# Order of the Vector engine's side jobs at the start of the second FFN instance: the second up-weight sums and the last late activation block

A Trainium2 kernel in raw Bass, reviewed for correctness before it was run.

## The reference

~~~python
import numpy as np
import jax
import jax.numpy as jnp
def _softmax(x, axis=-1):
    return jax.nn.softmax(x, axis=axis)
def _gelu(x):
    return jax.nn.gelu(x, approximate=True)
def _silu(x):
    return jax.nn.silu(x)
def _sigmoid(x):
    return jax.nn.sigmoid(x)
def _layernorm(x, axis=-1, eps=1e-05):
    m = jnp.mean(x, axis=axis, keepdims=True)
    v = jnp.var(x, axis=axis, keepdims=True)
    return (x - m) / jnp.sqrt(v + eps)
def _scatter_add(tgt, idx, src, axis=0):
    return tgt.at[idx].add(src)
def _segment_sum(src, seg, n):
    return jax.ops.segment_sum(src, seg, n)
kernel_name = 'mk_xattn_ffn_d1_seqx_r4_d72389'
def setup_inputs(seed: int=0):
    np.random.seed(seed)
    _w = jnp.asarray
    def _rec_inputs():
        import jax
        import jax.numpy as jnp
        _rk = jax.random.key(seed)
        x = -0.0003929 + 0.9999 * jax.random.normal(jax.random.fold_in(_rk, 1), (16, 128, 1024), jnp.float32)
        _lenS = 128 - jax.random.randint(jax.random.fold_in(_rk, 7), (16,), 0, max(1, 128 // 4) + 1, jnp.int32)
        _lenS2 = 128 - jax.random.randint(jax.random.fold_in(_rk, 8), (16,), 0, max(1, 128 // 4) + 1, jnp.int32)
        _ctx_1024P = jax.random.normal(jax.random.fold_in(_rk, 11), (16, 16, 256), jnp.float32)
        _ctx_1024c = jax.random.dirichlet(jax.random.fold_in(_rk, 511), 0.3 * jnp.ones((16,), jnp.float32), (16, 128))
        _ctx_1024t = jnp.einsum('bsk,bkd->bsd', _ctx_1024c, _ctx_1024P)
        _ctx_1024t = _ctx_1024t * jax.lax.rsqrt(jnp.mean(jnp.square(_ctx_1024t)) + 1e-12) * 0.953939
        ctx_1024 = -1.39393e-06 + 0.999914 * (_ctx_1024t + 0.3 * jax.random.normal(jax.random.fold_in(_rk, 611), (16, 128, 256), jnp.float32))
        return (x, ctx_1024)
    x, ctx_1024 = _rec_inputs()
    def _L0_xattn_setup():
        import jax, jax.numpy as jnp
        import numpy as np
        import math
        DIM_V = 128
        key = jax.random.key(seed)
        k1, k2, k3, k4, k5, k6 = jax.random.split(key, 6)
        B, C, N, M = (8, DIM_V, 1024, 256)
        pcd_up = jax.random.normal(k1, (B, C, N), dtype=jnp.float32)
        pcd_down = jax.random.normal(k2, (B, C, M), dtype=jnp.float32)
        s = 1.0 / math.sqrt(C)
        Wq = jax.random.normal(k3, (C, C), dtype=jnp.float32) * s
        Wk = jax.random.normal(k4, (C, C), dtype=jnp.float32) * s
        Wv = jax.random.normal(k5, (C, C), dtype=jnp.float32) * s
        Wskip = jax.random.normal(k6, (C, C), dtype=jnp.float32) * s
        return {'pcd_up': pcd_up, 'pcd_down': pcd_down, 'Wq': Wq, 'Wk': Wk, 'Wv': Wv, 'Wskip': Wskip}
    _L0_xattn_all = _L0_xattn_setup()
    _L0_xattn_in = {k: v for k, v in _L0_xattn_all.items() if k in ('Wq', 'Wk', 'Wv', 'Wskip')}
    del _L0_xattn_all
    def _L0_ffn_setup():
        import jax, jax.numpy as jnp
        import numpy as np
        GROUP = 64
        def dequantize(W_q, scale, zero):
            out, half = W_q.shape
            hi = W_q >> 4 & 15
            lo = W_q & 15
            w = jnp.stack([hi, lo], axis=-1).reshape(out, half * 2).astype(scale.dtype)
            w = w.reshape(out, -1, GROUP)
            w = (w - zero[:, :, None]) * scale[:, :, None]
            return w.reshape(out, half * 2)
        key = jax.random.key(seed)
        ks = jax.random.split(key, 10)
        hidden, inter = (1024, 2752)
        B, S = (4, 256)
        x = jax.random.normal(ks[0], (B, S, hidden), dtype=jnp.float32)
        gate_Wq = jax.random.randint(ks[1], (inter, hidden // 2), 0, 64, dtype=jnp.int32)
        up_Wq = jax.random.randint(ks[2], (inter, hidden // 2), 0, 64, dtype=jnp.int32)
        down_Wq = jax.random.randint(ks[3], (hidden, inter // 2), 0, 64, dtype=jnp.int32)
        gate_scale = jax.random.uniform(ks[4], (inter, hidden // GROUP)) * 0.01 + 0.0001
        gate_zero = jax.random.uniform(ks[5], (inter, hidden // GROUP)) * 15.0
        up_scale = jax.random.uniform(ks[6], (inter, hidden // GROUP)) * 0.01 + 0.0001
        up_zero = jax.random.uniform(ks[7], (inter, hidden // GROUP)) * 15.0
        down_scale = jax.random.uniform(ks[8], (hidden, inter // GROUP)) * 0.01 + 0.0001
        down_zero = jax.random.uniform(ks[9], (hidden, inter // GROUP)) * 15.0
        return {'x': x, 'gate_Wq': gate_Wq, 'up_Wq': up_Wq, 'down_Wq': down_Wq, 'gate_scale': gate_scale, 'gate_zero': gate_zero, 'up_scale': up_scale, 'up_zero': up_zero, 'down_scale': down_scale, 'down_zero': down_zero}
    _L0_ffn_all = _L0_ffn_setup()
    _L0_ffn_in = {k: v for k, v in _L0_ffn_all.items() if k in ('gate_Wq', 'up_Wq', 'down_Wq', 'gate_scale', 'gate_zero', 'up_scale', 'up_zero', 'down_scale', 'down_zero')}
    del _L0_ffn_all
    return {'x': x, 'ctx_1024': ctx_1024, 'L0_xattn_Wq': _L0_xattn_in['Wq'], 'L0_xattn_Wk': _L0_xattn_in['Wk'], 'L0_xattn_Wv': _L0_xattn_in['Wv'], 'L0_xattn_Wskip': _L0_xattn_in['Wskip'], 'L0_ffn_gate_Wq': _L0_ffn_in['gate_Wq'], 'L0_ffn_up_Wq': _L0_ffn_in['up_Wq'], 'L0_ffn_down_Wq': _L0_ffn_in['down_Wq'], 'L0_ffn_gate_scale': _L0_ffn_in['gate_scale'], 'L0_ffn_gate_zero': _L0_ffn_in['gate_zero'], 'L0_ffn_up_scale': _L0_ffn_in['up_scale'], 'L0_ffn_up_zero': _L0_ffn_in['up_zero'], 'L0_ffn_down_scale': _L0_ffn_in['down_scale'], 'L0_ffn_down_zero': _L0_ffn_in['down_zero']}
def reference(x, ctx_1024, L0_xattn_Wq, L0_xattn_Wk, L0_xattn_Wv, L0_xattn_Wskip, L0_ffn_gate_Wq, L0_ffn_up_Wq, L0_ffn_down_Wq, L0_ffn_gate_scale, L0_ffn_gate_zero, L0_ffn_up_scale, L0_ffn_up_zero, L0_ffn_down_scale, L0_ffn_down_zero):
    import jax
    import jax.numpy as jnp
    def _L0_xattn_ref(pcd_up, pcd_down, Wq, Wk, Wv, Wskip):
        import jax, jax.numpy as jnp
        import numpy as np
        import math
        DIM_V = 128
        q = jnp.einsum('oc,bcn->bon', Wq, pcd_up)
        k = jnp.einsum('oc,bcm->bom', Wk, pcd_down)
        v = jnp.einsum('oc,bcm->bom', Wv, pcd_down)
        C = q.shape[1]
        scale = jnp.sqrt(jnp.asarray(C, dtype=q.dtype))
        energy = jnp.einsum('bcn,bcm->bnm', q, k) / scale
        attention = jax.nn.softmax(energy, axis=-1)
        x = jnp.einsum('bnm,bcm->bcn', attention, v)
        skip = jnp.einsum('oc,bcn->bon', Wskip, pcd_up)
        return skip + x
    def _L0_ffn_ref(x, gate_Wq, up_Wq, down_Wq, gate_scale, gate_zero, up_scale, up_zero, down_scale, down_zero):
        import jax, jax.numpy as jnp
        import numpy as np
        GROUP = 64
        def dequantize(W_q, scale, zero):
            out, half = W_q.shape
            hi = W_q >> 4 & 15
            lo = W_q & 15
            w = jnp.stack([hi, lo], axis=-1).reshape(out, half * 2).astype(scale.dtype)
            w = w.reshape(out, -1, GROUP)
            w = (w - zero[:, :, None]) * scale[:, :, None]
            return w.reshape(out, half * 2)
        Wg = dequantize(gate_Wq, gate_scale, gate_zero)
        Wu = dequantize(up_Wq, up_scale, up_zero)
        Wd = dequantize(down_Wq, down_scale, down_zero)
        g = jnp.einsum('bsh,ih->bsi', x, Wg)
        u = jnp.einsum('bsh,ih->bsi', x, Wu)
        h = jax.nn.silu(g) * u
        return jnp.einsum('bsi,hi->bsh', h, Wd)
    x = x + _L0_xattn_ref(_layernorm(x, axis=-1), ctx_1024, L0_xattn_Wq, L0_xattn_Wk, L0_xattn_Wv, L0_xattn_Wskip)
    x = x + _L0_ffn_ref(_layernorm(x, axis=-1), L0_ffn_gate_Wq, L0_ffn_up_Wq, L0_ffn_down_Wq, L0_ffn_gate_scale, L0_ffn_gate_zero, L0_ffn_up_scale, L0_ffn_up_zero, L0_ffn_down_scale, L0_ffn_down_zero)
    return x
_drawn_inputs = setup_inputs
def setup_inputs(seed=0):
    import zlib
    import numpy as np
    out = dict(_drawn_inputs(seed))
    spreads = {}
    factors = {}
    for name, (base, spread) in spreads.items():
        noise = np.random.default_rng([zlib.crc32(name.encode()), seed]).standard_normal(out[name].shape)
        drawn = base * np.exp(spread * noise) if base else spread * noise
        out[name] = jnp.asarray(drawn.astype(out[name].dtype))
    for name, factor in factors.items():
        out[name] = (out[name] * factor).astype(out[name].dtype)
    return out
~~~

## The kernel before

This version deadlocked:

~~~text
DeadlockException: Deadlock detected!
simulate(): machine quiescent with 21 timeline(s) still parked — deadlock:
  core 0 I-191: parked on SemWait { wait: SyncWait { sync_type: semaphore, id: 154, ant_name: Some("s_weight_lo"), wait_mode: sem_ge_imm, wait_value: Some(8), wait_reg: None }, receive_overhead_ns: 0 }
  core 0 I-2259: parked on SemWait { wait: SyncWait { sync_type: semaphore, id: 162, ant_name: Some("s_m1"), wait_mode: sem_ge_imm, wait_value: Some(2), wait_reg: None }, receive_overhead_ns: 12 }
  core 0 I-4574: parked on SemWait { wait: SyncWait { sync_type: semaphore, id: 152, ant_name: Some("s_comb"), wait_mode: sem_ge_imm, wait_value: Some(7), wait_reg: None }, receive_overhead_ns: 8 }
  core 0 I-4576: parked on DeviceAcquire { device: Engine { engine: Activation, component: WAIT_STAGE }, role: OTHER, parts: DeviceParts { mask: 65535, mode: 0 } }
  core 0 I-4578: parked on DeviceAcquire { device: Engine { engine: Activation, component: WAIT_STAGE }, role: OTHER, parts: DeviceParts { mask: 65535, mode: 0 } }
  core 0 I-4580: parked on DeviceAcquire { device: Engine { engine: Activation, component: WAIT_STAGE }, role: OTHER, parts: DeviceParts { mask: 65535, mode: 0 } }
  core 0 I-4582: parked on DeviceAcquire { device: Engine { engine: Activation, component: WAIT_STAGE }, role: OTHER, parts: DeviceParts { mask: 65535, mode: 0 } }
[cut]
~~~

Parts that the change does not touch are left out, as marked.

~~~python
from contextlib import ExitStack
import numpy as np
import concourse.bass as bass
from concourse import mybir
F32 = mybir.dt.float32
F16 = mybir.dt.float16
BF16 = mybir.dt.bfloat16
I32 = mybir.dt.int32
ALU = mybir.AluOpType
ACT = mybir.ActivationFunctionType
X_AXIS = mybir.AxisListType.X
P = 128
B, C, N = 16, 128, 1024
M = 256
INTER = 2752
GROUP = 64
EPS = 1e-5
NT = N // P
NTH = NT // 2
H = N // 2
TOK = B * C
J = N // 256
PAIRS = INTER // 256
HALF = P // 2
WARM_UP = 10
EARLY = 1
JW = 1024
QG = P // (GROUP // 2)
NOUT = 512
W11, W12, W22, S2, S3, S4, S1 = range(7)
X11, X21, X22, T1, T2, T3, T4 = range(7)
NOP = 7
GROUPS = 2
QUADS = 4
GT = TOK // GROUPS
XROWS = 5
STAGES = 4
# ... lines 38 to 46 left out
STEPS = B + 1
LATE = [(6, T3), (6, T4), (7, X21), (7, X22), (7, T1), (7, T2), (7, T3), (7, T4)]
UNITS = [u for i in range(STEPS) for u in units_of_step(i)] + LATE
NTH_UNIT = {u: n for n, u in enumerate(UNITS)}
UNITS_BEFORE = [sum(len(units_of_step(j)) for j in range(i)) for i in range(STEPS + 1)]
def build(nc, x, ctx_in, att_weights, packed, grids, scales, zeros, out):
    ctx = ExitStack()
    with ctx:
        def sb(name, shape, dt):
            return ctx.enter_context(nc.sbuf_tensor(name, shape, dt))
        def sem(name):
            return ctx.enter_context(nc.semaphore(name))
# ... lines 59 to 102 left out
        ps = ctx.enter_context(nc.psum_tensor("ps", [P, 8, 512], F32))
# ... lines 104 to 570 left out
        def _(act):
# ... lines 572 to 747 left out
            def first_second_up(at):
                if at == 4:
                    plain_hi(2, 1)
                if at == 5:
                    block_hi(LATE[6])
            def second_up_and_down(p):
                def work(at):
                    if at == 0:
# ... lines 756 to 769 left out
            instance(0, 0, 0, nothing, late_blocks, first_second_up)
            instance(1, 1, 0, end_of(0, 0, 0), last_block, second_up_and_down(0))
            instance(2, 2, 0, end_of(1, 1, 0), nothing, nothing)
            for n in range(XROWS):
                act.wait_ge(s_store[n], 16 * len(range(n, B, XROWS)))
            instance(3, 3, 0, end_of(2, 2, 0), first_tiles(0), next_up(0))
            def pair(p, body):
                done = 2 * B * (p - 1)
                instance(4 * p, 0, done + 8, end_of(4 * p - 1, 3, 0), middle_tiles(p - 1), second_up(p))
                instance(4 * p + 1, 1, done + 24, end_of(4 * p, 0, done + 16), last_tiles(p - 1),
                         second_up_and_down(p))
                if body:
                    instance(4 * p + 2, 2, done + 32, end_of(4 * p + 1, 1, done + 32), nothing, nothing)
# ... lines 783 to 833 left out
        def _(dve):
# ... lines 835 to 930 left out
                    dve.wait_ge(s_res, 2 * (i - 1) + 2)
                    row_stats(1, i - 1)
                if a:
                    inverse_total(i, 1)
            q_int, r_int, d_int = quant[:, :], raw[:, :], raw_d[:, :]
            q, r, rd = (t.bitcast(F32) for t in (q_int, r_int, d_int))
            q0, q1, r0_, r1 = q[:, 0:512], q[:, 512:1024], r[:, 0:512], r[:, 512:1024]
            def w_half(e, wp, first, n):
                return w_gu[e][:, wp, first:first + n, :].rearrange("p o n -> p (o n)")
            def nibbles(src, nibble):
                dve.tensor_scalar(q_int, src, 4, 15, ALU.logical_shift_right, ALU.bitwise_and).then_inc(s_nibble, 1)
                dve.tensor_scalar(src, src, 15, None, ALU.bitwise_and).then_inc(s_nibble, 1)
            def minus_zero(t_int, n, cols=slice(0, JW)):
                dve.wait_ge(s_nibble, n)
                dve.tensor_tensor(t_int.bitcast(F32)[:, cols], t_int[:, cols], grid[:, 1, cols],
                                  ALU.subtract).then_inc(s_minus_zero, 1)
            def times_scale(t, n, power, cols=slice(0, JW)):
                dve.wait_ge(s_minus_zero, n)
                dve.scalar_tensor_tensor(out=t[:, cols], in0=t[:, cols], scalar=pow2[:, power:power + 1],
                                         in1=grid[:, 0, cols], op0=ALU.mult, op1=ALU.mult).then_inc(s_weight, 1)
            def lo_of(dst, src, hi, n):
                dve.wait_ge(s_weight_hi, n)
                dve.tensor_tensor(dst, src, hi, ALU.subtract).then_inc(s_weight_lo, 1)
            def plain_lo(e, hi):
                lo_of(w_half(e, 1, W11, 1), q0, w_half(e, 0, W11, 1), hi + 1)
                lo_of(w_half(e, 1, W12, 2), r, w_half(e, 0, W12, 2), hi + 2)
            def first_sums():
                dve.tensor_tensor(r1, q1, r1, ALU.add).then_inc(s_comb, 1)
                dve.tensor_tensor(q1, q0, q1, ALU.subtract).then_inc(s_comb, 1)
            def second_sums(comb):
                dve.wait_ge(s_comb, comb + 1)
                dve.tensor_tensor(q0, r1, q0, ALU.subtract).then_inc(s_comb, 1)
                dve.wait_ge(s_comb, comb + 3)
                dve.tensor_tensor(r0_, r0_, q0, ALU.subtract).then_inc(s_comb, 1)
            def mixed_lo(e, hi):
                lo_of(w_half(e, 1, S2, 2), q, w_half(e, 0, S2, 2), hi + 3)
                lo_of(w_half(e, 1, S4, 2), r, w_half(e, 0, S4, 2), hi + 4)
            for b in range(2):
                x_arrived(b)
                row_stats(0, b)
                normalize(0, b)
            def first_raw():
                dve.wait_ge(s_raw_in, 16)
                nibbles(r_int, 0)
            def first_minus(nib):
                dve.wait_ge(s_grid_in, 16 * QG)
                minus_zero((q_int, r_int)[nib], nib + 1)
            first_job = {
                2: powers_of_two,
                4: first_raw,
                5: lambda: first_minus(0),
                6: lambda: first_minus(1),
                7: lambda: times_scale(q, 1, 6),
                8: lambda: times_scale(r, 2, 6),
                11: lambda: plain_lo(0, 0),
                12: first_sums,
                13: lambda: second_sums(0),
                14: lambda: mixed_lo(0, 0),
            }
            step(0)
            extremes()
            for i in range(1, STEPS):
                step(i, first_job.get(i))
            def bank(idx, k):
                return ps[:, 3 * (idx % 2) + k, :]
            def u1_out(n, idx):
                dve.wait_ge(s_p6, n + 1)
                dve.wait_ge(s_m1, n + 1)
                dve.tensor_tensor(u1[:, idx % 2, :], bank(idx, 1), m1s[:, idx % 2, :], ALU.add).then_inc(s_u1, 1)
            def u2_out(n, idx):
                dve.wait_ge(s_p7, n + 1)
                dve.tensor_tensor(u2[:, idx % 2, :], bank(idx, 1), m1s[:, idx % 2, :], ALU.add).then_inc(s_u2, 1)
            def c22_out(n, idx):
                dve.wait_ge(s_p5, n + 1)
                dve.wait_ge(s_u2, n + 1)
                dve.tensor_tensor(u2[:, idx % 2, :], bank(idx, 2), u2[:, idx % 2, :], ALU.add).then_inc(s_c22, 1)
            def c21_out(n, idx):
                dve.wait_ge(s_p4, n + 1)
                dve.tensor_tensor(m1s[:, idx % 2, :], bank(idx, 1), m1s[:, idx % 2, :], ALU.add).then_inc(s_c21, 1)
            def c12_out(n, idx):
                dve.wait_ge(s_p3, n + 1)
                dve.tensor_tensor(u1[:, idx % 2, :], bank(idx, 2), u1[:, idx % 2, :], ALU.add).then_inc(s_c12, 1)
            def h0_out(n, idx):
                a = act_h[:, idx % 2, :]
                dve.wait_ge(s_c21, n + 1)
                dve.wait_ge(s_silu0, n + 1)
                dve.scalar_tensor_tensor(out=a, in0=m1s[:, idx % 2, :], scalar=pow2[:, 9:10], in1=a,
                                         op0=ALU.mult, op1=ALU.mult).then_inc(s_h0, 1)
            def h1_out(n, idx):
                a = u1[:, idx % 2, :]
                dve.wait_ge(s_silu1, n + 1)
                dve.scalar_tensor_tensor(out=a, in0=u2[:, idx % 2, :], scalar=pow2[:, 9:10], in1=a,
                                         op0=ALU.mult, op1=ALU.mult).then_inc(s_h1, 1)
            def lo0(n, idx):
                e, g = idx // 2, idx % 2
                cols = slice(GT * g, GT * g + 512)
                dve.wait_ge(s_hi0, n + 1)
                dve.tensor_tensor(h_lo[:, e, cols], act_h[:, idx % 2, :], h_hi[:, e, cols], ALU.subtract
                                  ).then_inc(s_lo0, 1)
            def lo1(n, idx):
                e, g = idx // 2, idx % 2
                cols = slice(GT * g + 512, GT * g + 1024)
                dve.wait_ge(s_hi1, n + 1)
                dve.tensor_tensor(h_lo[:, e, cols], u1[:, idx % 2, :], h_hi[:, e, cols], ALU.subtract
                                  ).then_inc(s_lo1, 1)
            def instance(n, idx, before, work):
                work(0)
                before(0)
                u1_out(n, idx)
                before(1)
                work(1)
                u2_out(n, idx)
                work(2)
                c22_out(n, idx)
                work(3)
                c21_out(n, idx)
                h0_out(n, idx)
                work(4)
                c12_out(n, idx)
                lo0(n, idx)
                work(5)
            def nothing(at):
                pass
            def end_of(n, idx):
                def before(at):
                    if at == 0:
                        h1_out(n, idx)
                    else:
                        lo1(n, idx)
                return before
            def second_up(p):
                def work(at):
                    if at == 1:
                        dve.wait_ge(s_raw_in, 32 * p + 32)
                        nibbles(r_int, 6 * p + 2)
                    if at == 2:
                        dve.wait_ge(s_grid_in, 16 * QG * (3 * p + 2))
                        minus_zero(q_int, 6 * p + 3)
                        minus_zero(r_int, 6 * p + 4)
                    if at == 3:
                        times_scale(q, 6 * p + 3, 6)
                        times_scale(r, 6 * p + 4, 6)
                    if at == 5:
                        plain_lo(1, 10 * p + 4)
                return work
            def second_up_and_down(p):
                def work(at):
                    if at == 0:
                        first_sums()
                        second_sums(8 * p + 4)
                    if at == 1:
                        mixed_lo(1, 10 * p + 4)
                    if at == 2:
                        dve.wait_ge(s_raw_d_in, 16 * p + 16)
                        nibbles(d_int, 6 * p + 4)
                    if at == 3:
                        dve.wait_ge(s_grid_in, 16 * QG * (3 * p + 3))
                        minus_zero(q_int, 6 * p + 5)
                        minus_zero(d_int, 6 * p + 6)
                    if at == 4:
                        times_scale(q, 6 * p + 5, 7)
                    if at == 5:
                        times_scale(rd, 6 * p + 6, 7)
                return work
            def down_and_next_up(p):
                def work(at):
                    if at == 1:
                        for nib, src in enumerate((q, rd)):
                            lo_of(w_d[:, 1, nib, :], src, w_d[:, 0, nib, :], 10 * p + 9 + nib)
                    if at == 2:
                        dve.wait_ge(s_raw_in, 32 * p + 48)
                        nibbles(r_int, 6 * p + 6)
                    if at == 3:
                        dve.wait_ge(s_grid_in, 16 * QG * (3 * p + 4))
                        minus_zero(q_int, 6 * p + 7)
                        minus_zero(r_int, 6 * p + 8)
                    if at == 4:
                        times_scale(q, 6 * p + 7, 6)
                    if at == 5:
                        times_scale(r, 6 * p + 8, 6)
                return work
            def next_up(p):
                def work(at):
                    if at == 1:
                        plain_lo(0, 10 * p + 10)
                    if at == 2:
                        first_sums()
                    if at == 3:
                        second_sums(8 * p + 8)
                    if at == 5:
                        mixed_lo(0, 10 * p + 10)
                return work
            def first_instance(at):
                block_lo(LATE[at + (at > 1)])
                if at == 1:
                    block_lo(LATE[2])
                second_up(0)(at)
                if at == 4:
                    dve.wait_ge(s_mixed, 4 * (B // 2))
            def second_instance(at):
                if at == 0:
                    block_lo(LATE[7])
                second_up_and_down(0)(at)
            normalize(1, B - 1)
            instance(0, 0, nothing, first_instance)
            instance(1, 1, end_of(0, 0), second_instance)
            instance(2, 2, end_of(1, 1), down_and_next_up(0))
            instance(3, 3, end_of(2, 2), next_up(0))
            with nc.Fori(1, PAIRS, 1, engines=[dve.engine], hint_back_edge=True) as p:
                instance(4 * p, 0, end_of(4 * p - 1, 3), second_up(p))
                instance(4 * p + 1, 1, end_of(4 * p, 0), second_up_and_down(p))
                instance(4 * p + 2, 2, end_of(4 * p + 1, 1), down_and_next_up(p))
                instance(4 * p + 3, 3, end_of(4 * p + 2, 2), next_up(p))
            n0 = 4 * PAIRS
            def y_weights(at):
                if at == 1:
                    dve.wait_ge(s_raw_in, 32 * PAIRS + 32)
                    nibbles(r_int, 6 * PAIRS + 2)
                if at == 2:
                    dve.wait_ge(s_grid_in, 16 * QG * (3 * PAIRS + 2))
                    minus_zero(q_int, 6 * PAIRS + 3, slice(0, 512))
                    minus_zero(r_int, 6 * PAIRS + 4, slice(0, 512))
                if at == 3:
                    times_scale(q, 6 * PAIRS + 3, 6, slice(0, 512))
                    times_scale(r, 6 * PAIRS + 4, 6, slice(0, 512))
                if at == 5:
                    lo_of(w_half(1, 1, W11, 1), q0, w_half(1, 0, W11, 1), 10 * PAIRS + 5)
                    lo_of(w_half(1, 1, W12, 1), r0_, w_half(1, 0, W12, 1), 10 * PAIRS + 6)
            def last_nibbles(y):
                dve.wait_ge(s_raw_d_in, 16 * (PAIRS + 1 + y))
                size = P // 4 if y else P // 2
                for lo in range(0, P, 2 * size):
                    dve.tensor_scalar(q_int[lo:lo + size, :], d_int[lo:lo + size, :], 4, 15,
                                      ALU.logical_shift_right, ALU.bitwise_and)
                    nibble = dve.tensor_scalar(q_int[lo + size:lo + 2 * size, :],
                                               d_int[lo + size:lo + 2 * size, :], 15, None, ALU.bitwise_and)
                nibble.then_inc(s_nibble, 1)
            def last_weights(y):
                dve.wait_ge(s_grid_in, 16 * QG * (3 * PAIRS + 3 + y))
                minus_zero(q_int, 6 * PAIRS + 5 + y)
                times_scale(q, 6 * PAIRS + 5 + y, 7)
            def last_lo(y):
                dve.wait_ge(s_weight_hi, 10 * PAIRS + 7 + y)
                rows = slice(HALF, P) if y else slice(0, P)
                lo = w_d[rows, 0, 1, :] if y else w_d[rows, 1, 0, :]
                dve.tensor_tensor(lo, q[rows, :], w_d[rows, 0, y, :], ALU.subtract).then_inc(s_weight_lo, 1)
            def x_down(at):
                if at == 2:
                    last_nibbles(0)
                if at == 3:
                    last_weights(0)
            def y_h(at):
                a = act_h[0:HALF, at % 2, :]
                dve.wait_ge(s_ysilu, at + 1)
                dve.scalar_tensor_tensor(out=a, in0=ps[HALF:P, at, :], scalar=pow2[HALF:P, 9:10], in1=a,
                                         op0=ALU.mult, op1=ALU.mult).then_inc(s_yh, 1)
            def y_lo(at):
                cols = slice(512 * at, 512 * at + 512)
                dve.wait_ge(s_yhi, at + 1)
                dve.tensor_tensor(h_lo[0:HALF, 1, cols], act_h[0:HALF, at % 2, :], h_hi[0:HALF, 1, cols],
                                  ALU.subtract).then_inc(s_ylo, 1)
            instance(n0, 0, end_of(n0 - 1, 3), y_weights)
            instance(n0 + 1, 1, end_of(n0, 0), x_down)
            last_lo(0)
            h1_out(n0 + 1, 1)
            dve.wait_ge(s_down, 2 * B * PAIRS)
            dve.memset(h_all[HALF:P, 3072:4096], 0.0)
            last_nibbles(1)
            y_h(0)
            lo1(n0 + 1, 1)
            last_weights(1)
            y_lo(0)
            last_lo(1)
            for at in range(1, 4):
                y_h(at)
                y_lo(at)
def kernel(x, ctx_1024, L0_xattn_Wq, L0_xattn_Wk, L0_xattn_Wv, L0_xattn_Wskip, L0_ffn_gate_Wq, L0_ffn_up_Wq,
           L0_ffn_down_Wq, L0_ffn_gate_scale, L0_ffn_gate_zero, L0_ffn_up_scale, L0_ffn_up_zero,
           L0_ffn_down_scale, L0_ffn_down_zero):
    import concourse.bacc as bacc
    from concourse.bass_utils import run_bass_kernel_spmd
    cut = PAIRS * 256
    cut_y = cut + P
    def gate_up_layout(gate, up, rows):
        a = np.stack([np.asarray(gate), np.asarray(up)])
        a = a.reshape(2, INTER, J, rows)
        full = a[:, :cut].reshape(2, PAIRS, P, 2, J, rows).transpose(1, 3, 5, 0, 4, 2)
        tile_x = a[:, cut:cut_y].reshape(2, P // 2, 2, J, rows).transpose(4, 0, 3, 2, 1)
        tile_y = a[:, cut_y:].reshape(2, P // 4, 2, J, rows).transpose(4, 3, 0, 2, 1).reshape(rows, 1, J, P)
        tile_y = np.concatenate([tile_y, np.zeros_like(tile_y)], axis=1)
        return full.reshape(PAIRS, 2, rows, JW), tile_x.reshape(1, rows, JW), tile_y.reshape(1, rows, JW)
    def down_layout(a, rows):
        a = np.asarray(a).T
        x0, y0 = PAIRS * rows, PAIRS * rows + rows // 2
        return a[:x0].reshape(PAIRS, 1, rows, N), np.tile(a[x0:y0], (2, 1))[None], np.tile(a[y0:], (4, 1))[None]
    def jobs(gate, up, down, rows):
        pairs_gu, x_gu, y_gu = gate_up_layout(gate, up, rows)
        pairs_d, x_d, y_d = down_layout(down, rows)
        pairs = np.concatenate([pairs_gu, pairs_d], axis=1).reshape(3 * PAIRS, rows, JW)
        return np.concatenate([pairs, x_gu, y_gu, x_d, y_d])
    packed = jobs(L0_ffn_gate_Wq, L0_ffn_up_Wq, L0_ffn_down_Wq, P)
    grids = np.stack([jobs(L0_ffn_gate_scale, L0_ffn_up_scale, L0_ffn_down_scale, QG),
                      jobs(L0_ffn_gate_zero, L0_ffn_up_zero, L0_ffn_down_zero, QG)], axis=2)
    arrays = {
        "x": np.asarray(x),
        "ctx": np.asarray(ctx_1024),
        "att_weights": np.stack([np.asarray(L0_xattn_Wq), np.asarray(L0_xattn_Wk), np.asarray(L0_xattn_Wv).T,
                                 np.asarray(L0_xattn_Wskip).T], axis=1),
        "packed": packed,
        "grids": grids,
        "scales": np.stack([np.asarray(a).reshape(P, -1) for a in
                            (L0_ffn_gate_scale, L0_ffn_up_scale, L0_ffn_down_scale)]),
        "zeros": np.stack([np.asarray(a).reshape(P, -1) for a in
                           (L0_ffn_gate_zero, L0_ffn_up_zero, L0_ffn_down_zero)]),
    }
    arrays = {k: np.ascontiguousarray(a) for k, a in arrays.items()}
    nc = bacc.Bacc("TRN2", target_bir_lowering=False, num_devices=1, dynamic_dma_scratch_size=4096)
    args = [nc.dram_tensor(k, a.shape, mybir.dt.from_np(a.dtype), kind="ExternalInput").ap()
            for k, a in arrays.items()]
    out = nc.dram_tensor("out", (B, C, N), F32, kind="ExternalOutput").ap()
    build(nc, *args, out)
    r = run_bass_kernel_spmd(nc, [arrays], core_ids=[0])
    return r.results[0]["out"]
~~~

## The change

The Vector engine interleaves its product evacuations with two side jobs: preparing the next Strassen-style weight combinations, and finishing the last activation blocks left over from the attention phase. The change makes the second instance issue the weight sums first and the low part of `LATE[7]` afterwards. ScalarE, which rounds the combined weights and then the last block, then gets the sums before the Vector engine waits for the last block. Arithmetic, buffers and semaphore totals stay as they were.

~~~diff
--- before.py
+++ after.py
@@ -1127,11 +1127,11 @@
                 second_up(0)(at)
                 if at == 4:
                     dve.wait_ge(s_mixed, 4 * (B // 2))
             def second_instance(at):
+                second_up_and_down(0)(at)
                 if at == 0:
                     block_lo(LATE[7])
-                second_up_and_down(0)(at)
             normalize(1, B - 1)
             instance(0, 0, nothing, first_instance)
             instance(1, 1, end_of(0, 0), second_instance)
             instance(2, 2, end_of(1, 1), down_and_next_up(0))
~~~

## The check

The check is the build for the chip, then a run in the instruction-level simulator with its race detector on. The run must end, and the outputs must be finite and agree with the reference within bounds. The ways it can end:

A. it passes
B. a data race: two accesses to the same memory (SBUF, PSUM or DRAM) that nothing orders, a PSUM bank conflict among them
C. a semaphore race: a wait that different increments can meet, or an increment or clear that is not ordered with a wait and can change what the wait sees
D. deadlock or hang: instructions wait on each other for ever, whether the build finds the cycle, the simulator stops, or the run times out
E. NaN or inf turns up in an output or on the way
F. wrong values: finite, but they differ from the reference by more than the check allows
G. a read of memory that was never written or still holds another tile's data, or an access out of bounds
H. the build refuses the kernel: no space, an operand or instruction that the hardware rules do not allow, or a check of the builder such as low-precision accumulation
I. the chip stops the program with an error

## The review, before the run

**The old cycle.** ScalarE was parked on `s_comb` >= 7. Step jobs 12 and 13 raise `s_comb` to 4. The next four increments come from `first_sums()` and `second_sums(8 * p + 4)` with p = 0, in `second_up_and_down(0)(0)`. The third of these, `dve.tensor_tensor(q0, r1, q0, ALU.subtract)`, brings the count to 7.

In the old order `block_lo(LATE[7])` stood in front of all four. The dump cuts off the Vector engine's wait. The best fit is that it waited there for the high half of `LATE[7]`, which ScalarE's `last_block` makes in the same instance after its mixed-weight work.

The other two shown waits follow from this. `s_m1` >= 2 needs ScalarE to evacuate instance 1. `s_weight_lo` >= 8 needs 2 + 2 + 2 from the earlier low parts plus 2 from `mixed_lo(1, 4)` at `at == 1`.

**The new order.** The sums now run first.
- `first_sums` has no wait and takes `s_comb` to 6.
- `second_sums(4)` waits for 5, increments to 7, waits for 7 and increments to 8. Every wait is met by an earlier instruction of the same queue.
- ScalarE's wait for 7 can therefore be met without any ScalarE progress, so the shown cycle is cut.
- The swap cannot add a cycle, because it only puts self-contained work in front of `block_lo(LATE[7])`.

**Can another cycle remain?** This is the least trusted place, because the bodies of ScalarE's `instance` and `last_block` are left out. After `block_lo(LATE[7])` the Vector engine issues `h1_out(0, 0)`, `u1_out(1, 1)` and `lo1(0, 0)`. ScalarE must therefore reach the high half of `LATE[7]` before it needs `s_h1` >= 1 or `s_u1` >= 2. If `last_block` runs at position 0, beside the weight work, this holds. If it runs behind the rounding of h1, the two engines stop again. ScalarE's other likely need, `s_c12` >= 1, was met in instance 0. Other trips do not use this function.

**Races on q and r.** `first_sums` writes `r1` and `q1` while the plain parts were read from `q0` and `r`.
- The ScalarE readers are done: `plain_lo(1, 4)` waits for `s_weight_hi` 5 and 6.
- The Vector engine's own reads come earlier in its queue.
- The Trainium skill's "VectorE: DVE Perf Modes" warns that a same-engine read-after-write needs a semaphore. The reads here depend on `times_scale` results that ScalarE already consumed before raising `s_weight_hi`. `second_sums` has its own waits.
- In the loop, `second_up(p)(5)` is followed directly by `second_up_and_down(p)(0)`, so the new adjacency is the one already used for p = 1 to 9.

**Races on the late block.** The move does not cross `lo0(0, 0)`, `h1_out` or `lo1`, so its order against the visible h and u buffer writes is unchanged. The Vector queue passes `s_mixed` >= 32 at `at == 4` of instance 0, in front of both the old and the new place. `LATE` blocks are still finished in order 0 to 7, so a consumer that counts units sees the same unit at each count.

**Counts after the change.**
- `s_weight_hi`: pair 0 uses 1 to 10, and `plain_lo(0, 10 * p + 10)` continues at 11.
- `s_comb`: 8 per pair, `8 * p + 4` and `8 * p + 8`, leaving 84 after p = 9.
- `s_nibble`: bases 2, 4 and 6 agree with two increments per job.
- `s_weight_lo`: still reaches 8 only after `mixed_lo(1, 4)`, so the raw reload stays behind the last read.

**Values, shapes, memory, build.** No operand, shape, dtype or access pattern changes. The block and the sums work on different data, so numerics stay as written. No PSUM bank is touched by the sums. The previous version built and simulated as far as instance 1, so a build refusal is unlikely. The later loop and tail have not been shown running with the late blocks, which leaves some risk of a race or wrong values there.

Chances: A 0.63, B 0.10, C 0.03, D 0.15, E 0.01, F 0.05, G 0.01, H 0.01, I 0.01.

Forecast: A.

## The result

The version failed with a data race.

~~~text
RaceCondition: Single-core race (core 0)
WRITE(raw) without proper synchronization with prior op READ(raw) which is DVE instruction #390, but this WRITE is only synchronized with DVE instructions through #385.
Prior Instruction I-5905 : DVE TensorTensor wait:S[s_weight_hi]>=6 out=[dt.float16@w_gu1_set+4096:[[7168, 128], [1, 1024]]] in=[dt.float32@raw_set:[[1024, 128], [1, 1024]], dt.float16@w_gu1_set+512:[[7168, 128], [1, 1024]]] op=AluOpType.subtract  update:S[s_weight_lo]++1
Current Instruction I-5906 : DVE TensorTensor out=[dt.float32@raw_set+512:[[1024, 128], [1, 512]]] in=[dt.float32@quant_set+512:[[1024, 128], [1, 512]], dt.float32@raw_set+512:[[1024, 128], [1, 512]]] op=AluOpType.add  update:S[s_comb]++1
~~~

## The repair

A later version passed the same check. Against the failing version:

~~~diff
--- before.py
+++ after.py
@@ -931,40 +931,43 @@
                     dve.wait_ge(s_res, 2 * (i - 1) + 2)
                     row_stats(1, i - 1)
                 if a:
                     inverse_total(i, 1)
             q_int, r_int, d_int = quant[:, :], raw[:, :], raw_d[:, :]
             q, r, rd = (t.bitcast(F32) for t in (q_int, r_int, d_int))
             q0, q1, r0_, r1 = q[:, 0:512], q[:, 512:1024], r[:, 0:512], r[:, 512:1024]
             def w_half(e, wp, first, n):
                 return w_gu[e][:, wp, first:first + n, :].rearrange("p o n -> p (o n)")
-            def nibbles(src, nibble):
+            def nibbles(src, lo):
+                wait(dve, s_weight_lo, lo)
                 dve.tensor_scalar(q_int, src, 4, 15, ALU.logical_shift_right, ALU.bitwise_and).then_inc(s_nibble, 1)
                 dve.tensor_scalar(src, src, 15, None, ALU.bitwise_and).then_inc(s_nibble, 1)
             def minus_zero(t_int, n, cols=slice(0, JW)):
                 dve.wait_ge(s_nibble, n)
                 dve.tensor_tensor(t_int.bitcast(F32)[:, cols], t_int[:, cols], grid[:, 1, cols],
                                   ALU.subtract).then_inc(s_minus_zero, 1)
             def times_scale(t, n, power, cols=slice(0, JW)):
                 dve.wait_ge(s_minus_zero, n)
                 dve.scalar_tensor_tensor(out=t[:, cols], in0=t[:, cols], scalar=pow2[:, power:power + 1],
                                          in1=grid[:, 0, cols], op0=ALU.mult, op1=ALU.mult).then_inc(s_weight, 1)
             def lo_of(dst, src, hi, n):
                 dve.wait_ge(s_weight_hi, n)
                 dve.tensor_tensor(dst, src, hi, ALU.subtract).then_inc(s_weight_lo, 1)
             def plain_lo(e, hi):
                 lo_of(w_half(e, 1, W11, 1), q0, w_half(e, 0, W11, 1), hi + 1)
                 lo_of(w_half(e, 1, W12, 2), r, w_half(e, 0, W12, 2), hi + 2)
-            def first_sums():
+            def first_sums(lo, comb):
+                dve.wait_ge(s_weight_lo, lo + 2)
                 dve.tensor_tensor(r1, q1, r1, ALU.add).then_inc(s_comb, 1)
+                dve.wait_ge(s_comb, comb + 1)
                 dve.tensor_tensor(q1, q0, q1, ALU.subtract).then_inc(s_comb, 1)
             def second_sums(comb):
-                dve.wait_ge(s_comb, comb + 1)
+                dve.wait_ge(s_comb, comb + 2)
                 dve.tensor_tensor(q0, r1, q0, ALU.subtract).then_inc(s_comb, 1)
                 dve.wait_ge(s_comb, comb + 3)
                 dve.tensor_tensor(r0_, r0_, q0, ALU.subtract).then_inc(s_comb, 1)
             def mixed_lo(e, hi):
                 lo_of(w_half(e, 1, S2, 2), q, w_half(e, 0, S2, 2), hi + 3)
                 lo_of(w_half(e, 1, S4, 2), r, w_half(e, 0, S4, 2), hi + 4)
             for b in range(2):
                 x_arrived(b)
                 row_stats(0, b)
@@ -977,19 +980,19 @@
                 minus_zero((q_int, r_int)[nib], nib + 1)
             first_job = {
                 2: powers_of_two,
                 4: first_raw,
                 5: lambda: first_minus(0),
                 6: lambda: first_minus(1),
                 7: lambda: times_scale(q, 1, 6),
                 8: lambda: times_scale(r, 2, 6),
                 11: lambda: plain_lo(0, 0),
-                12: first_sums,
+                12: lambda: first_sums(0, 0),
                 13: lambda: second_sums(0),
                 14: lambda: mixed_lo(0, 0),
             }
             step(0)
             extremes()
             for i in range(1, STEPS):
                 step(i, first_job.get(i))
             def bank(idx, k):
                 return ps[:, 3 * (idx % 2) + k, :]
@@ -1056,71 +1059,71 @@
                     if at == 0:
                         h1_out(n, idx)
                     else:
                         lo1(n, idx)
                 return before
             def second_up(p):
                 def work(at):
                     if at == 1:
                         dve.wait_ge(s_raw_in, 32 * p + 32)
-                        nibbles(r_int, 6 * p + 2)
+                        nibbles(r_int, 10 * p + 4)
                     if at == 2:
                         dve.wait_ge(s_grid_in, 16 * QG * (3 * p + 2))
                         minus_zero(q_int, 6 * p + 3)
                         minus_zero(r_int, 6 * p + 4)
                     if at == 3:
                         times_scale(q, 6 * p + 3, 6)
                         times_scale(r, 6 * p + 4, 6)
                     if at == 5:
                         plain_lo(1, 10 * p + 4)
                 return work
             def second_up_and_down(p):
                 def work(at):
                     if at == 0:
-                        first_sums()
+                        first_sums(10 * p + 4, 8 * p + 4)
                         second_sums(8 * p + 4)
                     if at == 1:
                         mixed_lo(1, 10 * p + 4)
                     if at == 2:
                         dve.wait_ge(s_raw_d_in, 16 * p + 16)
-                        nibbles(d_int, 6 * p + 4)
+                        nibbles(d_int, 10 * p + 8)
                     if at == 3:
                         dve.wait_ge(s_grid_in, 16 * QG * (3 * p + 3))
                         minus_zero(q_int, 6 * p + 5)
                         minus_zero(d_int, 6 * p + 6)
                     if at == 4:
                         times_scale(q, 6 * p + 5, 7)
                     if at == 5:
                         times_scale(rd, 6 * p + 6, 7)
                 return work
             def down_and_next_up(p):
                 def work(at):
                     if at == 1:
                         for nib, src in enumerate((q, rd)):
                             lo_of(w_d[:, 1, nib, :], src, w_d[:, 0, nib, :], 10 * p + 9 + nib)
                     if at == 2:
                         dve.wait_ge(s_raw_in, 32 * p + 48)
-                        nibbles(r_int, 6 * p + 6)
+                        nibbles(r_int, 10 * p + 10)
                     if at == 3:
                         dve.wait_ge(s_grid_in, 16 * QG * (3 * p + 4))
                         minus_zero(q_int, 6 * p + 7)
                         minus_zero(r_int, 6 * p + 8)
                     if at == 4:
                         times_scale(q, 6 * p + 7, 6)
                     if at == 5:
                         times_scale(r, 6 * p + 8, 6)
                 return work
             def next_up(p):
                 def work(at):
                     if at == 1:
                         plain_lo(0, 10 * p + 10)
                     if at == 2:
-                        first_sums()
+                        first_sums(10 * p + 10, 8 * p + 8)
                     if at == 3:
                         second_sums(8 * p + 8)
                     if at == 5:
                         mixed_lo(0, 10 * p + 10)
                 return work
             def first_instance(at):
                 block_lo(LATE[at + (at > 1)])
                 if at == 1:
                     block_lo(LATE[2])
@@ -1139,30 +1142,31 @@
             with nc.Fori(1, PAIRS, 1, engines=[dve.engine], hint_back_edge=True) as p:
                 instance(4 * p, 0, end_of(4 * p - 1, 3), second_up(p))
                 instance(4 * p + 1, 1, end_of(4 * p, 0), second_up_and_down(p))
                 instance(4 * p + 2, 2, end_of(4 * p + 1, 1), down_and_next_up(p))
                 instance(4 * p + 3, 3, end_of(4 * p + 2, 2), next_up(p))
             n0 = 4 * PAIRS
             def y_weights(at):
                 if at == 1:
                     dve.wait_ge(s_raw_in, 32 * PAIRS + 32)
-                    nibbles(r_int, 6 * PAIRS + 2)
+                    nibbles(r_int, 10 * PAIRS + 4)
                 if at == 2:
                     dve.wait_ge(s_grid_in, 16 * QG * (3 * PAIRS + 2))
                     minus_zero(q_int, 6 * PAIRS + 3, slice(0, 512))
                     minus_zero(r_int, 6 * PAIRS + 4, slice(0, 512))
                 if at == 3:
                     times_scale(q, 6 * PAIRS + 3, 6, slice(0, 512))
                     times_scale(r, 6 * PAIRS + 4, 6, slice(0, 512))
                 if at == 5:
                     lo_of(w_half(1, 1, W11, 1), q0, w_half(1, 0, W11, 1), 10 * PAIRS + 5)
                     lo_of(w_half(1, 1, W12, 1), r0_, w_half(1, 0, W12, 1), 10 * PAIRS + 6)
             def last_nibbles(y):
+                dve.wait_ge(s_weight_lo, 10 * PAIRS + 6 + y)
                 dve.wait_ge(s_raw_d_in, 16 * (PAIRS + 1 + y))
                 size = P // 4 if y else P // 2
                 for lo in range(0, P, 2 * size):
                     dve.tensor_scalar(q_int[lo:lo + size, :], d_int[lo:lo + size, :], 4, 15,
                                       ALU.logical_shift_right, ALU.bitwise_and)
                     nibble = dve.tensor_scalar(q_int[lo + size:lo + 2 * size, :],
                                                d_int[lo + size:lo + 2 * size, :], 15, None, ALU.bitwise_and)
                 nibble.then_inc(s_nibble, 1)
             def last_weights(y):
~~~

## Which parts matter

Each of these was run through the same check:

- only the part of the repair at lines 940 to 940 (from `def nibbles(src, nibble):`) of the failing version: failed with a data race, as before
- only the part of the repair at lines 1085 to 1085 (from `nibbles(d_int, 6 * p + 4)`) of the failing version: failed with a data race, as before
- only the part of the repair at lines 1148 to 1160 (from `nibbles(r_int, 6 * PAIRS + 2)`) of the failing version: failed with a data race, as before
- the repair without its part at lines 940 to 940 (from `def nibbles(src, nibble):`) of the failing version: failed with a data race ("RaceCondition: Single-core race (core 0) / WRITE(quant) without proper synchronization with prior op READ(quant) which is DVE instruction #399, but this WRITE is only synchronized with DVE instructions through #397. / Prior Instruction I-5926 : DVE TensorTensor wait:S[s_weight_hi]>=7 out=[dt.float16@w_gu1_set+5120:[[7168, 128], [1, 1024]]] in=[dt.float32@quant_set:[[1024, 128], [1, 1024]], dt.float16@w_gu1_set+1536:[[7168, 128], [1, 1024]]] op=AluOpType.subtract  update:S[s_weight_lo]++1")
- the repair without its part at lines 1085 to 1085 (from `nibbles(d_int, 6 * p + 4)`) of the failing version: failed with a data race ("RaceCondition: Single-core race (core 0) / WRITE(quant) without proper synchronization with prior op READ(quant) which is DVE instruction #399, but this WRITE is only synchronized with DVE instructions through #397. / Prior Instruction I-5927 : DVE TensorTensor wait:S[s_weight_hi]>=7 out=[dt.float16@w_gu1_set+5120:[[7168, 128], [1, 1024]]] in=[dt.float32@quant_set:[[1024, 128], [1, 1024]], dt.float16@w_gu1_set+1536:[[7168, 128], [1, 1024]]] op=AluOpType.subtract  update:S[s_weight_lo]++1")
- the repair without its part at lines 1148 to 1160 (from `nibbles(r_int, 6 * PAIRS + 2)`) of the failing version: failed with a data race ("RaceCondition: Single-core race (core 0) / WRITE(quant) without proper synchronization with prior op READ(quant) which is DVE instruction #1125, but this WRITE is only synchronized with DVE instructions through #1123. / Prior Instruction I-6353 : DVE TensorTensor wait:S[s_weight_hi]>=107 out=[dt.float16@w_d_all_set+2048:[[4096, 128], [1, 1024]]] in=[dt.float32@quant_set:[[1024, 128], [1, 1024]], dt.float16@w_d_all_set:[[4096, 128], [1, 1024]]] op=AluOpType.subtract  update:S[s_weight_lo]++1")

## Why

**The fault.** Instance 0 ends with `second_up(0)(5)`, that is `plain_lo(1, 4)`. Its second instruction is `lo_of(w_half(e, 1, W12, 2), r, w_half(e, 0, W12, 2), hi + 2)`. It waits for `s_weight_hi` >= 4 + 2 = 6, reads all 1024 columns of `raw`, and increments `s_weight_lo`. This is I-5905.

`instance` begins with `work(0)`. After the change, `second_instance(0)` therefore goes straight to `first_sums()`. Its first line is `dve.tensor_tensor(r1, q1, r1, ALU.add)`, with no wait, and it writes columns 512 to 1023 of `raw`. This is I-5906. Nothing orders that write behind the completion of the read except their place in one queue. The tool counts I-5906 as synchronized only through #385, while the read is #390.

**Relation to the change.** The old order had `block_lo(LATE[7])` between the two. Its body is left out, and the old run deadlocked. Whether the pair was ordered there is not settled. In the loop, `second_up(p)(5)` followed by `second_up_and_down(p)(0)` has the same adjacency in both versions. The first call, step job 12, drew no report in this run; it belongs to the step after the one that runs `plain_lo(0, 0)`.

**What removes it.** `dve.wait_ge(s_weight_lo, lo + 2)` in `first_sums`, called with `10 * p + 4`, waits for 6 at p = 0. The counts are 2 from `plain_lo(0, 0)`, 2 from `mixed_lo(0, 0)` and 2 from `plain_lo(1, 4)`. The sixth increment is I-5905's own, so this is a real completion order and a cure.

The runs agree. Without the part at line 940, the new arguments to `nibbles` go unused, as the old ones did. The effective changes left are those in `first_sums`, `second_sums` and `last_nibbles`, and the last belongs to the tail. That run got past the `raw` pair and failed later on `quant`. The three parts run alone all failed with a data race, so none of them is enough alone.

**Further members of the same family.** The runs show that those three parts are needed as well.
- `nibbles` writes `q_int` while `mixed_lo(1, 4)`, waiting for `s_weight_hi` >= 7, may still be reading `q`. The new wait in `nibbles` needs `10 * p + 8`, which is 8 at p = 0. The old argument `6 * p + 4` gives 4, which is met too early, and that run raced.
- In the tail, `last_lo(0)` waits for 107 and reads `q`, and `last_nibbles(1)` then overwrites it. The new wait `10 * PAIRS + 6 + y` is 107 for y = 1, which is `last_lo(0)`'s own increment.

**What is not settled.** No run leaves out the `s_comb` waits (`comb + 1` in `first_sums`, `comb + 2` in `second_sums`), or the arguments `10 * p + 4` and `10 * p + 10` to `nibbles`, on their own. The part at lines 1148 to 1160 was removed as a whole, so its `10 * PAIRS + 4` is not separately proved.

The checker does not object to every unwaited write after a read. The passing version keeps `dve.tensor_scalar(q_int, src, 4, 15, ...)` followed at once by a write of `src`. The exact rule is not shown. The new `first_job` lambda only fits the new signature.

## On a chip

Not settled. The Trainium skill's "VectorE: DVE Perf Modes" reports stale data on trn2 for a same-engine read after a write without a semaphore, but gives no measurement for a write behind an earlier read. Harm would need I-5906's first write to land before I-5905 has finished reading `raw`. The same page says that the next op does not start until the pipe empties, but also that a next op that is not held starts earlier, and it does not say by how much.

## The review in hindsight

The review looked at this very pair and closed it with "The Vector engine's own reads come earlier in its queue." It took queue order as enough for a write after a read, and asked for a semaphore only for a read after a write. It also wrote that "the new adjacency is the one already used for p = 1 to 9". The earlier version stopped in instance 1 and did not reach that loop, so the loop was no evidence; as printed it holds the same unwaited pair.

The printed code showed the gap. `lo_of` increments `s_weight_lo`, and no printed Vector line waits on it. `first_sums` has no wait at all, and `nibbles` never uses its argument `nibble`. For the writes in `first_sums` at this place, and for the write of `q_int` by `nibbles(d_int, 6 * p + 4)`, asking which printed wait proves the last `lo_of` complete gives no answer.

The deadlock reading of the swap is supported: the passing version keeps the new order. The least trust was put in the left-out ScalarE code, while the fault lay in printed Vector code.

## What to carry to other kernels

When reordering makes two instructions of one engine adjacent, check writes after reads as well as reads after writes, and name the wait that proves the earlier reader complete. In these runs the race detector did not accept program order in one queue for the reported pairs. A semaphore that the reader increments does not order the write unless the writer, or something that the writer waits for, waits for at least that reader's own count, so compute the count: a wait for 4 still raced where the reader's own increment was the seventh. A loop that has never run is no evidence that its pattern is safe.
